# A change to a kernel

A Trainium2 kernel in raw Bass. Each change is traced through the code before it is run; then its result is given, and at the end why.

## The inputs

The reference program's inputs, by name, type and shape:

~~~text
x: float32 [8, 256, 128]
ctx_1024: float32 [8, 256, 128]
L0_attn_W_dkv: float32 [128, 32]
L0_attn_W_uk: float32 [32, 512]
L0_attn_W_uv: float32 [32, 512]
L0_attn_W_dq: float32 [128, 64]
L0_attn_W_uq: float32 [64, 512]
L0_attn_W_qr: float32 [64, 256]
L0_attn_W_kr: float32 [128, 32]
L0_attn_W_out: float32 [512, 128]
L0_attn_idx_wq: float32 [128, 256]
L0_attn_idx_wk: float32 [128, 64]
L0_attn_idx_w: float32 [4]
L0_attn_raw_delta: float32 [16]
L0_ffn_gate_w: float32 [8, 128]
L0_ffn_w1: float32 [8, 128, 512]
L0_ffn_b1: float32 [8, 512]
L0_ffn_w2: float32 [8, 512, 128]
L0_ffn_b2: float32 [8, 128]
~~~

## The kernel

This version passes the check below. Parts that the changes do not touch are left out, as marked.

~~~python
from contextlib import ExitStack
import numpy as np
import concourse.bass as bass
from concourse import mybir
from concourse.mybir import EngineType
ALU = mybir.AluOpType
ACT = mybir.ActivationFunctionType
F32 = mybir.dt.float32
BF16 = mybir.dt.bfloat16
U32 = mybir.dt.uint32
F32R = mybir.dt.float32r
I32 = mybir.dt.int32
AX = mybir.AxisListType.X
NB, L, DM = 8, 256, 128
NH, CKV, DR, DH, CQ = 8, 32, 32, 64, 64
# ... lines 16 to 18 left out
NE, FF = 8, 512
# ... lines 20 to 22 left out
SLOTS = TQ * FAR
SW = 96 + 4 * FAR
SCALE = (DH + DR) ** -0.5
EPS = 1e-5
TAKEN = -3.4e38
NS = 20
SCORES_AT = (5.5, 6, 7, 8, 9.5, 10.5, 11.5, 12.5)
# ... lines 30 to 38 stand in the diff
WB = B2_AT + DM
# ... lines 40 to 57 stand in the diff
                table[step + (s + late) // NS, (s + late) % NS] = n
    return at, gather, first, second
TILE_AT, GATHER_AT, SUM_AT, NORM_AT = plan()
def constants():
    c = {}
    p = np.arange(128)
    c["ident"] = np.eye(128)
# ... lines 65 to 70 left out
    half = DR // 2
# ... lines 72 to 104 left out
    for par in range(2):
# ... lines 106 to 109 left out
    c["expert_no"] = np.tile(np.arange(8.0), (128, 1))
# ... lines 111 to 117 left out
    def __init__(self, sem, per, lead=0):
        self.sem, self.per, self.lead = sem, per, lead
    def at(self, n, k):
        return (n + self.lead) * self.per + k
class Own:
    def __init__(self, eng, sig):
        self.eng, self.sig, self.n, self.k = eng, sig, 0, 0
    def batch(self, s, n):
        self.n = n
        if s < 0:
            assert self.k in (0, self.sig.per), (self.sig.sem.name, self.k, self.sig.per)
            self.k = 0
    def did(self, ins):
        ins.then_inc(self.sig.sem, 1)
        self.k += 1
        return self.k
    def wait(self, k):
        self.eng.wait_ge(self.sig.sem, self.sig.at(self.n, k))
# ... lines 136 to 140 left out
        self.n, self.par, self.half = n, par, half
        self.first, self.last = (isinstance(n, int) and n == k for k in (0, NB - 1))
# ... lines 143 to 147 left out
def build(nc, io, out):
    ctx = ExitStack()
    with ctx:
        sb = lambda name, shape, dt=F32: ctx.enter_context(nc.sbuf_tensor(name, shape, dt))
        pb = lambda name: ctx.enter_context(nc.psum_tensor(name, [128, 512], F32))
        def sig(name, per, lead=0):
            return Sig(ctx.enter_context(nc.semaphore(name)), per, lead)
        con = constants()
        cat, parts = {}, []
        at = 0
# ... lines 158 to 168 left out
        C = lambda name, rows=128: cst[0:rows, cat[name][0]:cat[name][1]]
        wkv = sb("wkv", [128, 64])
        x2 = sb("x2", [128, NB, 2, DM])
# ... lines 172 to 212 left out
        qall = sb("qall", [128, 2, L * NH])
# ... lines 214 to 223 left out
        xr, cn = sb("xr", [128, 2, 2, DM]), sb("cn", [128, 2, 2, DM])
# ... lines 225 to 237 left out
        v8, i8, f8 = sb("v8", [128, NB, 2, 8]), sb("i8", [128, 2, 8], U32), sb("f8", [128, 2, 8])
        hm, hot = sb("hm", [128, 2, 2, 2, NE]), sb("hot", [128, 2, NE], BF16)
        before, ones = sb("before", [128, 128], BF16), sb("ones", [128, 128], BF16)
        taken, place = sb("taken", [128, NE]), sb("place", [128, 2, 2, NE])
        qq, qs, slot = sb("qq", [128, 4, NE]), sb("qs", [128, 4]), sb("slot", [128, NB, 4], U32)
        most = max(NE * len(b) * L // 128 for b, _ in GROUPS)
        flag, upto, row0 = sb("flag", [128, most]), sb("upto", [128, most]), sb("row0", [128, NE])
        past, owner = sb("past", [1, MOST, NE]), sb("owner", [1, MOST])
        lrow = sb("lrow", [1, len(GROUPS), MOST], I32)
        x2T = sb("x2T", [128, L])
        acc = sb("acc", [128, 2, 2, DM])
# ... lines 249 to 254 stand in the diff
        bM = pb("bM")
        TURNED, LATENT, WEIGHED = 0, 256, 384
        bW = [pb("bW0"), pb("bW1")]
        bC = pb("bC")
        bH = pb("bH")
        bR = pb("bR")
# ... lines 261 to 266 left out
        d_out = [sig(f"d_out{i}", 16, 1) for i in range(2)]
# ... lines 268 to 307 left out
        own_vd, own_vf, own_ad = sig("own_vd", 12, 1), sig("own_vf", 6, 1), sig("own_ad", 1, 1)
        f_st, f_rs = sig("f_st", 1, 1), sig("f_rs", 1, 1)
        f_sum, f_root, f_ln, own_gf = sig("f_sum", 1), sig("f_root", 1), sig("f_ln", 2), sig("own_gf", 2)
        d_clear, d_sent = sig("d_clear", 0), sig("d_sent", 64)
        own_vl = sig("own_vl", 5)
        l_slot, own_vs = sig("l_slot", 1), sig("own_vs", 3)
        l_row = sig("l_row", 1)
        d_xs = [sig(f"d_xs{k}", 16) for k in range(NX)]
# ... lines 316 to 329 stand in the diff
                    return Inst(n, n % 2, n // 2) if 0 <= n < NB else None
                for s in range(NS):
                    def run(f, at_, k, lead):
                        for own, i in ((at_ + lead, batch(k)), (at_ + lead - NS, batch(k + 1))):
                            if i is not None and own >= 0:
                                if own == 0:
# ... lines 336 to 343 left out
                    run(stage_c, s, -1, LEAD_C)
                    run(stage_b, s, 0, 0)
                    run(stage_d, s, -2, LEAD_D)
                    part(0)
                    run(stage_b, s + 0.25, 0, 0)
                    run(stage_a, s + 0.5, 1, LEAD_A)
                    run(stage_c, s + 0.5, -1, LEAD_C)
# ... lines 351 to 382 stand in the diff
            for s_ in d_put + d_out:
                sp.sem_inc(s_.sem, s_.per * s_.lead)
            def load(group, count, pairs):
                for dst, src in pairs:
                    sp.dma_start(dst, src).then_inc(group.sem, 16)
                assert 16 * len(pairs) == count
# ... lines 389 to 401 left out
            sp.dma_start(xn[:, 0, :, :], io["x"][0].rearrange("(t p) d -> p t d", p=128)).then_inc(d_x[0].sem, 16)
# ... lines 403 to 410 left out
            def stage_a(s, i):
                if s == 2 and not i.last:
                    q = 1 - i.par
                    sp.wait_ge(a_full.sem, a_full.at(i.n - 1, 1))
                    sp.dma_start(xn[:, q, :, :], io["x"][i.n + 1].rearrange("(t p) d -> p t d", p=128)).then_inc(d_x[q].sem, 16)
                if s == 13:
                    row = slots_dram[i.par]
                    put = row[0:128 * FAR].rearrange("(p j) -> p j", j=FAR)
                    sp.wait_ge(a_slot.sem, a_slot.at(i.n, 2))
                    sp.dma_start(put, ja[:, :]).then_inc(d_put[i.par].sem, 16)
                    put = row[128 * FAR:].rearrange("(p j) -> p j", j=FAR)
                    sp.dma_start(put, jb[:, :]).then_inc(d_put[i.par].sem, 16)
                    sp.wait_ge(d_put[i.par].sem, d_put[i.par].at(i.half, 32))
                    sp.wait_ge(o_ready.sem, o_ready.at(i.n - 1, 6))
                    sp.dma_start(sidx[:, :], row.rearrange("(o n) -> o n", o=1).broadcast_to([128, (L - WIN) * FAR])).then_inc(d_idx[i.par].sem, 16)
            def stage_b(s, i):
                if s == 2:
                    sp.wait_ge(c_av.sem, c_av.at(i.n - 2, 2))
                    sp.dma_start(xr[:, i.par, :, :], io["x"][i.n].rearrange("(t p) d -> p t d", p=128)).then_inc(d_cx[i.par].sem, 16)
                    sp.dma_start(cn[:, i.par, :, :], io["ctx"][i.n].rearrange("(t p) d -> p t d", p=128)).then_inc(d_cx[i.par].sem, 16)
                if s == 3 and i.first:
                    sp.wait_ge(s_zero.sem, 4)
# ... lines 433 to 437 left out
            def stage_c(s, i):
                pass
            def stage_d(s, i):
                pass
            experts = {}
            def load_rows(g, k):
                t = tile_no(g, k)
                if t >= NX:
                    sp.wait_ge(t_flip.sem, t_flip.at(t - NX, 1))
                sp.dma_start(xs[:, t % NX, :], xs_dram[g][128 * k:128 * k + 128, :]).then_inc(d_xs[t % NX].sem, 16)
            def load_weights(g, k):
                t = tile_no(g, k)
                if k % 4 == 0:
                    for m, v in enumerate(four(nc, EngineType.SP, lrow[:, g, :], k, NE - 1)):
                        experts[g, k + m] = v
# ... lines 453 to 458 stand in the diff
                sp.dma_start(ys_dram[g][128 * k:128 * k + 128, :], ot[:, t % NO, :]).then_inc(d_ys[t % NO].sem, 16)
            def tile_list(g):
                sp.wait_ge(l_row.sem, l_row.at(g, 1))
                for k in range(NW - 1):
                    load_weights(g, k)
                sp.wait_ge(d_sent.sem, d_sent.at(GROUPS[g][0][-1], 64))
                for k in range(NX):
                    load_rows(g, k)
            def tile(g, k, q):
                n = GROUPS[g][1]
# ... lines 469 to 474 stand in the diff
                        store(g, k - 1)
            def collect(n):
                pass
            def summed(n):
                pass
# ... lines 480 to 486 stand in the diff
        def _(pool):
            for s_ in (own_ga, g_kv, g_q, g_spl, own_gc, r_k, r_q, r_v):
                pool.sem_inc(s_.sem, s_.per * s_.lead)
            nc.gpsimd.memset(kdn[:, :, 32:96], 0.0).then_inc(s_zero.sem, 1)
            nc.gpsimd.memset(cnm[:, :, :, :], 0.0).then_inc(s_zero.sem, 1)
            nc.gpsimd.memset(high[:, :], 0xFFFFF000).then_inc(s_zero.sem, 1)
# ... lines 493 to 495 left out
            TT = nc.gpsimd.tensor_tensor
# ... lines 497 to 499 left out
            def stage_a(s, i):
                oa.batch(s, i.n)
                if s == 6:
# ... lines 503 to 509 left out
                    oa.wait(b)
                    d = oa.did(TT(kg1[:, :, :], ktab[:, :, 32:64], rot_c[:, 2, :, :], ALU.mult))
                    e = oa.did(TT(kg2[:, :, :], ktab[:, :, 64:96], rot_s[:, 2, :, :], ALU.mult))
                    oa.wait(e)
                    TT(kdn[:, :, 96:128], kg1[:, :, :], kg2[:, :, :], ALU.add).then_inc(g_kv.sem, 1)
                if s in (7, 9):
# ... lines 516 to 519 left out
                    oa.wait(a)
# ... lines 521 to 552 left out
            def stage_b(s, i):
# ... lines 554 to 563 left out
            def stage_c(s, i):
# ... lines 565 to 580 left out
            def stage_d(s, i):
                pass
            def collect(n):
                g = GROUP_OF[n]
                if n >= NG:
                    pool.wait_ge(f_st.sem, f_st.at(n - NG, 1))
                if n == GROUPS[g][0][0]:
                    done = FIRST_TILE[g] + GROUPS[g][1]
                    for k in range(NO):
                        pool.wait_ge(d_ys[k].sem, 16 * ((done - k + NO - 1) // NO))
                for k in range(2):
                    for t in range(2):
                        nc.gpsimd.indirect_dma_start(
                            gb[:, n % NG, 2 * k + t, :], None, ys_dram[g][:, :],
                            bass.IndirectOffsetOnAxis(ap=slot[:, n, 2 * k + t:2 * k + t + 1], axis=0)).then_inc(d_g[n % NG].sem, 16)
            def tile_list(g):
                if g == 0:
                    pool.wait_ge(d_clear.sem, CLEARED)
                for n in GROUPS[g][0]:
                    pool.wait_ge(l_slot.sem, l_slot.at(n, 1))
                    pool.wait_ge(c_x2.sem, c_x2.at(n, 1))
                    for k in range(2):
                        for t in range(2):
                            nc.gpsimd.indirect_dma_start(
                                xs_dram[g][:, :], bass.IndirectOffsetOnAxis(ap=slot[:, n, 2 * k + t:2 * k + t + 1], axis=0),
                                x2[:, n, t, :], None).then_inc(d_sent.sem, 16)
            def tile(g, k, q):
                pass
            os_ = Own(pool, own_gf)
            def summed(n):
                p = n % 2
                pool.wait_ge(d_g[n % NG].sem, d_g[n % NG].at(n // NG, 64))
                pool.wait_ge(d_out[p].sem, d_out[p].at(n // 2 - 1, 16))
                os_.batch(-1, n)
                a = acc[:, p, :, :]
                rows = gb[:, n % NG, :, :].rearrange("p (r t) d -> p r t d", r=2)
                gates = v8[:, n, :, 0:2].rearrange("p t (r o) -> p r t o", o=1).broadcast_to([128, 2, 2, DM])
                os_.wait(os_.did(TT(rows, rows, gates, ALU.mult)))
                os_.wait(os_.did(TT(a, rows[:, 0, :, :], rows[:, 1, :, :], ALU.add)))
                TT(a, a, x2[:, n, :, :], ALU.add).then_inc(f_sum.sem, 1)
            def normed(n):
                p = n % 2
                pool.wait_ge(f_root.sem, f_root.at(n, 1))
# ... lines 624 to 630 stand in the diff
            for s_ in (a_full, g_full, s_full, m_full, c_full, c_av, r_full):
                pe.sem_inc(s_.sem, s_.per * s_.lead)
            MM = nc.tensor.matmul
            ident = C("ident")
            def flip(dst, src, n, lo=0):
                return MM(dst, src, ident[lo:lo + n, lo:lo + n], is_transpose=True, start=True, stop=True)
# ... lines 637 to 645 left out
            flip(bS[:, 128:136], gate[:, :], NE).then_inc(w_full.sem, 1)
            pe.wait_ge(w_free.sem, 3)
            for h in range(NH):
                lo = 64 * (h % 2)
# ... lines 650 to 653 left out
            for j in range(2):
                for h in range(j, NH, 2):
                    lo, r = 64 * j, 32 * j
# ... lines 657 to 661 left out
            MM(bG[:, 256:512], wdqT[:, :], wqr[:, :], start=True, stop=True).then_inc(w_full.sem, 1)
            pe.wait_ge(w_free.sem, 7)
            pe.wait_ge(d_late.sem, LATE)
            held = {}
            def emptied_r():
                if "retained" in held:
                    pe.wait_ge(c_ret.sem, c_ret.at(*held["retained"]))
                if "logits" in held:
                    pe.wait_ge(r_lg.sem, r_lg.at(held["logits"], 1))
                if "counts" in held:
                    pe.wait_ge(r_place.sem, r_place.at(held["counts"], 1))
                if "flip" in held:
                    pe.wait_ge(t_xt.sem, t_xt.at(held["flip"], 1))
                if "second" in held:
                    pe.wait_ge(t_out.sem, t_out.at(held["second"], 1))
                held.clear()
            def stage_a(s, i):
# ... lines 679 to 703 left out
                if s == 3:
                    pe.wait_ge(a_free.sem, a_free.at(i.n, 3))
                    both = bank(3), bank(4)
                    for c in range(2):
                        for r in range(2):
                            lo = 64 * r
# ... lines 710 to 713 left out
                if s == 4.5:
                    both = bank(5), bank(6)
                    for c in range(2):
                        for r in range(2):
                            lo = 64 * r
# ... lines 719 to 811 left out
            def stage_b(s, i):
# ... lines 813 to 835 left out
            def stage_c(s, i):
# ... lines 837 to 901 left out
                if s == 17:
                    w = bank("tokens")
                    pe.wait_ge(c_x2.sem, c_x2.at(i.n, 1))
                    for t in range(2):
                        last = flip(w[:, 128 * t:128 * t + 128], x2[:, i.n, t, :], 128)
                    full(last)
            def stage_d(s, i):
                if s == 0:
                    pe.wait_ge(c_freeA.sem, c_freeA.at(i.n, C_BY.count("A")))
                    emptied_r()
                    for t in range(2):
# ... lines 913 to 919 stand in the diff
                    MM(bR[:, 24:32], ones[:, :], hot[:, 0, :], start=False, stop=True, skip_group_check=True)
                    MM(bR[:, 16:24], before[:, :], hot[:, 0, :], start=True, stop=True, skip_group_check=True)
                    MM(bR[:, 32:40], ones[:, :], hot[:, 0, :], start=True, stop=False, skip_group_check=True)
                    MM(bR[:, 32:40], ones[:, :], hot[:, 1, :], start=False, stop=True, skip_group_check=True).then_inc(r_full.sem, 1)
# ... lines 924 to 977 stand in the diff
                act.sem_inc(s_.sem, s_.per * s_.lead)
            AC = nc.scalar.activation
            copy = nc.scalar.copy
            act.wait_ge(d_delta.sem, DELTA)
            AC(dl[:, 1, :], dl[:, 0, :], ACT.Exp, scale=-1.0).then_inc(s_sin.sem, 1)
            act.wait_ge(s_dl.sem, 1)
            AC(dl[:, 4, :], dl[:, 2, :], ACT.Sin).then_inc(s_sin.sem, 1)
            AC(dl[:, 5, :], dl[:, 3, :], ACT.Sin).then_inc(s_sin.sem, 1)
# ... lines 986 to 1006 left out
            def stage_a(s, i):
                p = i.par
                full = lambda u: act.wait_ge(a_full.sem, a_full.at(i.n, u + 1))
                free = lambda ins: ins.then_inc(a_free.sem, 1)
# ... lines 1011 to 1068 left out
            def stage_b(s, i):
# ... lines 1070 to 1072 left out
                if s == int(s):
                    if s < NT:
# ... lines 1075 to 1077 left out
                        AC(pp[:, s % 2, 0:w], bS[:, 0:w] if s < T0 else pp[:, s % 2, :], ACT.Exp, scale=1.0 if s < T0 else -1.0,
                           bias=nmx[:, s % 2:s % 2 + 1], accum_out=lsum[:, s % 2:s % 2 + 1]).then_inc(s_exp.sem, 1)
# ... lines 1080 to 1097 left out
            def rsqrt_start(i, k):
# ... lines 1099 to 1101 left out
                AC(lnv[:, 2, :], lnv[:, 1, :], ACT.Exp, scale=-0.5).then_inc(ln_rs.sem, 1)
            def stage_c(s, i):
                full = lambda use: act.wait_ge(c_full.sem, c_full.at(i.n, C_AT[use] + 1))
                free = lambda ins: ins.then_inc(c_freeA.sem, 1)
# ... lines 1106 to 1115 left out
                if s in (9, 14):
# ... lines 1117 to 1119 left out
                    copy(rT[:, 128 * t:128 * t + 128], bR[:, 256 + 128 * t:384 + 128 * t]).then_inc(c_ret.sem, 1)
# ... lines 1121 to 1128 left out
                if s == 17:
                    full("tokens")
                    act.wait_ge(r_full.sem, r_full.at(i.n - 1, 1))
                    free(copy(x2T[:, :], bC[:, 0:256]))
            od = Own(act, own_ad)
            def stage_d(s, i):
                if s == 0:
                    act.wait_ge(r_lg.sem, r_lg.at(i.n, 1))
                    AC(ex[:, :, :], lg[:, :, :], ACT.Exp).then_inc(r_ex.sem, 1)
# ... lines 1138 to 1144 stand in the diff
                        act.wait_ge(t_second.sem, t_second.at(t - 2, 1))
                    w = first_bank(g, t)
                    for f in range(4):
                        last = AC(ht[:, t % 2, f, :], w[:, 128 * f:128 * f + 128], ACT.Relu,
                                  bias=wt[:, t % NW, FF + f:FF + f + 1])
                    last.then_inc(t_h.sem, 1)
            def collect(n):
                pass
            def summed(n):
                act.wait_ge(f_st.sem, f_st.at(n, 1))
                od.batch(-1, n)
                od.wait(od.did(AC(fln[:, 1, :], fln[:, 0, :], ACT.Ln)))
# ... lines 1157 to 1163 stand in the diff
            for s_ in (own_va, g_top, r_ks, r_qs, top_a, top_b, a_slot, o_ready, g_out, s_max, s_rec, s_nrm, c_freeV, ln_st, own_vc,
                       c_x1, c_x2, r_lg, r_m, r_place, own_vd, own_vf, f_st, ln_root):
                dve.sem_inc(s_.sem, s_.per * s_.lead)
            TT, TS, STT = nc.vector.tensor_tensor, nc.vector.tensor_scalar, nc.vector.scalar_tensor_tensor
            prep = Own(dve, s_prep)
            def link(ins):
                prep.wait(prep.did(ins))
# ... lines 1171 to 1177 left out
            TS(dl[:, 3, :], dl[:, 1, :], -np.pi, None, ALU.mult).then_inc(s_dl.sem, 1)
# ... lines 1179 to 1192 left out
            TT(rs, rs, rt, ALU.add).then_inc(s_rot.sem, 1)
# ... lines 1194 to 1200 left out
            nc.vector.tensor_copy(before[:, :], C("before"))
# ... lines 1202 to 1236 left out
            def stage_a(s, i):
# ... lines 1238 to 1261 left out
            def stage_b(s, i):
# ... lines 1263 to 1306 left out
            def moments(own, y, stats, m, ln, done):
                for t in range(2):
                    k = own.did(nc.vector.bn_stats(stats[:, t, :], y[:, t, :]))
                own.wait(k)
                settled()
                for t in range(2):
                    k = own.did(nc.vector.bn_aggr(m[:, t, :], stats[:, t, :]))
                own.wait(k)
                TS(ln[:, 0, :], m[:, :, 1], EPS, None, ALU.add).then_inc(done.sem, 1)
            def root(own, ln, done):
                own.wait(own.did(STT(ln[:, 3, :], ln[:, 2, :], -0.5, ln[:, 0, :], ALU.mult, ALU.mult)))
                own.wait(own.did(TT(ln[:, 4, :], ln[:, 3, :], ln[:, 2, :], ALU.mult)))
                STT(ln[:, 5, :], ln[:, 4, :], 1.5, ln[:, 2, :], ALU.add, ALU.mult).then_inc(done.sem, 1)
# ... lines 1320 to 1324 left out
            def stage_c(s, i):
                p = i.par
                full = lambda use: dve.wait_ge(c_full.sem, c_full.at(i.n, C_AT[use] + 1))
                free = lambda ins: ins.then_inc(c_freeV.sem, 1)
# ... lines 1329 to 1368 left out
            od, of = Own(dve, own_vd), Own(dve, own_vf)
            def over_experts(r):
                return mx2[:, r, :].rearrange("p (t o) -> p t o", o=1).broadcast_to([128, 2, NE])
            def router(i):
                dve.wait_ge(r_ex.sem, r_ex.at(i.n, 1))
                k = od.did(nc.vector.tensor_reduce(mx2[:, 1, :], ex[:, :, :], AX, ALU.add))
                od.wait(k)
                k = od.did(nc.vector.reciprocal(mx2[:, 2, :], mx2[:, 1, :]))
                od.wait(k)
                k = od.did(TT(pr8[:, :, :], ex[:, :, :], over_experts(2), ALU.mult))
                for t in range(2):
                    od.wait(k)
                    settled()
                    m = od.did(nc.vector.max(v8[:, i.n, t, :], pr8[:, t, :]))
                for t in range(2):
                    od.wait(m)
                    settled()
                    k = od.did(nc.vector.max_index(i8[:, t, :], v8[:, i.n, t, :], pr8[:, t, :]))
# ... lines 1387 to 1397 stand in the diff
                if s == 0:
                    dve.wait_ge(r_full.sem, r_full.at(i.n, 1))
                    k = od.did(nc.vector.tensor_reduce(mx2[:, 0, :], bR[:, 0:16].rearrange("p (t e) -> p t e", t=2), AX, ALU.max))
                    od.wait(k)
# ... lines 1402 to 1408 stand in the diff
                                  since.rearrange("p (o e) -> p o e", o=1).broadcast_to([128, 2, NE]), ALU.add))
                    od.wait(k)
                    TT(taken[:, :], bR[:, 32:40], since, ALU.add).then_inc(r_place.sem, 1)
            ol, os_ = Own(dve, own_vl), Own(dve, own_vs)
            def tile_list(g):
                ol.batch(-1, g)
                batches = GROUPS[g][0]
                dve.wait_ge(r_place.sem, r_place.at(batches[-1], 1))
                n = NE * len(batches) * L // 128
                each = lambda ap: ap.rearrange("p (e r) -> p e r", e=NE)
                k = ol.did(TT(each(flag[:, 0:n]), taken[:, :].rearrange("p (e o) -> p e o", o=1).broadcast_to([128, NE, n // NE]),
                              each(C(f"row_start{len(batches)}")), ALU.is_gt))
                ol.wait(k)
                k = ol.did(nc.vector.tensor_tensor_scan(upto[:, 0:n], flag[:, 0:n], flag[:, 0:n], 0.0, ALU.add, ALU.max))
                ol.wait(k)
                ends = each(upto[:, 0:n])[:, :, n // NE - 1]
                k = ol.did(TS(row0[:, 1:NE], ends[:, 0:NE - 1], 128.0, None, ALU.mult))
                ol.wait(k)
                for b in batches:
                    os_.batch(-1, b)
                    base = row0[:, :].rearrange("p (o e) -> p o e", o=1).broadcast_to([128, 2, NE])
                    k = os_.did(TT(place[:, b % 2, :, :], place[:, b % 2, :, :], base, ALU.add))
                    os_.wait(k)
                    k = os_.did(TT(qq[:, :, :].rearrange("p (r t) e -> p r (t e)", r=2),
                                   hm[:, b % 2, :, :, :].rearrange("p r t e -> p r (t e)"),
                                   place[:, b % 2, :, :].rearrange("p (o t) e -> p o (t e)", o=1).broadcast_to([128, 2, 2 * NE]), ALU.mult))
                    os_.wait(k)
                    k = os_.did(nc.vector.tensor_reduce(qs[:, :], qq[:, :, :], AX, ALU.add))
                    os_.wait(k)
                    nc.vector.tensor_copy(slot[:, b, :], qs[:, :]).then_inc(l_slot.sem, 1)
                    dve.wait_ge(l_slot.sem, l_slot.at(b, 1))
                ends_row = each(upto[0:1, 0:n])[:, :, n // NE - 1:n // NE].rearrange("p e o -> p o e")
                k = ol.did(TT(past[:, :, :], ends_row.broadcast_to([1, MOST, NE]),
                              C("tile_row", 1).rearrange("p (t e) -> p t e", e=NE), ALU.is_le))
                ol.wait(k)
                k = ol.did(nc.vector.tensor_reduce(owner[:, :], past[:, :, :], AX, ALU.add))
                ol.wait(k)
                TS(lrow[:, g, :], owner[:, :], NE - 1.0, None, ALU.min).then_inc(l_row.sem, 1)
            def tile(g, k, q):
                n = GROUPS[g][1]
                if q == 1 and k >= -2 and k + 2 < n:
                    t = tile_no(g, k + 2)
                    dve.wait_ge(t_flip.sem, t_flip.at(t, 1))
                    if t >= 2:
                        dve.wait_ge(t_first.sem, t_first.at(t - 2, 1))
                    w = bR[:, 128:256] if g < ALONE else (bS, bM)[t % 2][:, 0:128]
                    nc.vector.tensor_copy(xt[:, t % 2, :], w).then_inc(t_xt.sem, 1)
                if q == 1 and 0 <= k < n:
                    t = tile_no(g, k)
                    dve.wait_ge(t_second.sem, t_second.at(t, 1))
                    if t >= NO:
                        dve.wait_ge(d_ys[t % NO].sem, d_ys[t % NO].at(t // NO - 1, 16))
                    w = (bR if g < ALONE else bW[t % 2])[:, 0:128]
                    TT(ot[:, t % NO, :], w, wt[:, t % NW, B2_AT:], ALU.add).then_inc(t_out.sem, 1)
            def collect(n):
# ... lines 1464 to 1475 stand in the diff
_INS = ["x", "ctx_1024"] + ["L0_attn_" + n for n in (
    "W_dkv", "W_uk", "W_uv", "W_dq", "W_uq", "W_qr", "W_kr", "W_out", "idx_wq", "idx_wk", "idx_w", "raw_delta",
)] + ["L0_ffn_gate_w"]
def kernel(**inputs):
    import concourse.bacc as bacc
    from concourse.bass_utils import run_bass_kernel_spmd
    nc = bacc.Bacc("TRN2", target_bir_lowering=False, num_devices=1)
    arrays, io = {}, {}
    for name in _INS:
# ... lines 1485 to 1487 left out
        io[short] = nc.dram_tensor("in_" + name, a.shape, mybir.dt.from_np(a.dtype), kind="ExternalInput").ap()
# ... lines 1489 to 1494 left out
    io["experts"] = nc.dram_tensor("in_experts", packed.shape, F32, kind="ExternalInput").ap()
# ... lines 1496 to 1499 left out
~~~

## The check

Each version is built for the chip and then run in the instruction-level simulator with its race detector on. The run must end, and the outputs must be finite and agree with the reference within bounds. A version can fail by a data race, a semaphore race, a deadlock, NaN or inf, wrong values, a read of memory that it has not written, or a refusal by the build. The simulator fills memory that was never written with NaN and refuses most reads of bytes that still belong to an earlier tile.

## Change 1, to the kernel above

~~~diff
--- before.py
+++ after.py
@@ -30,9 +30,11 @@
 LEAD_A, LEAD_C, LEAD_D = 2, 2, 4
 def most_tiles(batches):
     return (2 * len(batches) * L + NE * 127) // 128
-GROUPS = tuple((b, most_tiles(b)) for b in ((0,), (1, 2), (3, 4), (5, 6), (7,)))
-GROUP_OF = [next(g for g, (b, _) in enumerate(GROUPS) if n in b) for n in range(NB)]
-FIRST_TILE = [sum(n for _, n in GROUPS[:g]) for g in range(len(GROUPS))]
+GROUPS = tuple((b, most_tiles(b)) for b in ((0,), (1, 2), (3, 4), (5, 6)))
+DENSE = NB - 1
+GROUP_OF = [next(g for g, (b, _) in enumerate(GROUPS) if n in b) for n in range(DENSE)]
+FIRST_TILE = [sum(n for _, n in GROUPS[:g]) for g in range(len(GROUPS) + 1)]
+TILES = FIRST_TILE[-1]
 ALONE = 3
 NX, NW, NO, NG = 4, 4, 3, 2
 W2_AT, B2_AT = FF + FF // 128, 2 * FF + FF // 128
@@ -40,18 +42,19 @@
 MOST = 16
 TILE_SLOTS = (0, 2, 4, 5, 8, 10, 13, 15, 17)
 LIST_SLOT, FIRST_SLOT = 2, 6
+END_SLOTS = (0, 1, 2, 3, 7, 8, 9, 9.5, 10, 11, 11.5, 12, 13, 13.5, 14, 15, 15.5, 16, 17, 17.5, 18, 19)
 def plan():
-    at, free = {}, [(step, s) for step in range(2, NB) for s in TILE_SLOTS] + [(NB, s) for s in range(NS + 4)]
-    for g, (batches, most) in enumerate(GROUPS[:-1]):
+    at, free = {}, [(step, s) for step in range(2, NB) for s in TILE_SLOTS] + [(NB, s) for s in END_SLOTS]
+    for g, (batches, most) in enumerate(GROUPS):
         for k in range(-2, most + 1):
-            here = next(p for p in free if p >= (batches[-1] + 2, FIRST_SLOT if batches[-1] + 2 < NB else 4))
+            here = next(p for p in free if p >= (batches[-1] + 2, FIRST_SLOT))
             free.remove(here)
             at[here] = (g, k)
     ends = {g: here for here, (g, k) in at.items()}
     gather, first, second = {}, {}, {}
-    for n in range(NB):
+    for n in range(DENSE):
         g = GROUP_OF[n]
-        if g in ends and ends[g][0] < NB or g == 2:
+        if g < ALONE:
             step, s = ends[g]
             s += 2 + 4 * (n - GROUPS[g][0][0])
             for table, late in ((gather, 0), (first, 3), (second, 4)):
@@ -249,6 +252,8 @@
         zt = acc[:, :, :, :].rearrange("p n t d -> p (n t d)")
         xs, xt = sb("xs", [128, NX, DM]), sb("xt", [128, 2, 128])
         wt, ht = sb("wt", [128, NW, WB]), sb("ht", [128, 2, 4, 128])
+        hs = qall[:, 1 - DENSE % 2, :].rearrange("p (u f c) -> p u f c", u=2, f=4)
+        accd, gg = xr[:, 1 - DENSE % 2, :, :], sb("gg", [128, 2, NE])
         ot, gb = sb("ot", [128, NO, DM]), sb("gb", [128, NG, 4, DM])
         fst, fmv, fln = sb("fst", [128, 2, 6]), sb("fmv", [128, 2, 2]), sb("fln", [128, 6, 2])
         bG, bS = pb("bG"), pb("bS")
@@ -316,14 +321,16 @@
         d_ys = [sig(f"d_ys{k}", 16) for k in range(NO)]
         d_g = [sig(f"d_g{k}", 64) for k in range(NG)]
         d_wt = [sig(f"d_wt{k}", 16) for k in range(NW)]
+        e_first, e_h, e_second, e_out = (sig(n, k) for n, k in (("e_first", 2), ("e_h", 2), ("e_second", 1), ("e_out", 1)))
+        own_ve, r_gate, e_ln = sig("own_ve", 0), sig("r_gate", 1), sig("e_ln", 1)
         t_flip, t_xt, t_first, t_h, t_second, t_out = (
             sig(n, 1) for n in ("t_flip", "t_xt", "t_first", "t_h", "t_second", "t_out"))
         def tile_no(g, k):
             return FIRST_TILE[g] + k
         def first_bank(g, t):
             return bH if g < ALONE else (bH, bG)[t % 2]
-        def program(stage_a, stage_b, stage_c, stage_d, tile_list, tile, collect, summed, normed):
-            listed = {GROUPS[g][0][-1] + 2: g for g in range(len(GROUPS) - 1)}
+        def program(stage_a, stage_b, stage_c, stage_d, tile_list, tile, collect, summed, normed, dense, dense_end):
+            listed = {GROUPS[g][0][-1] + 2: g for g in range(len(GROUPS))}
             for step in range(-2, NB + 1):
                 def batch(k):
                     n = step + k
@@ -351,32 +358,26 @@
                     run(stage_d, s + 0.5, -2, LEAD_D)
                     run(stage_b, s + 0.75, 0, 0)
                     part(1)
+                    if (step, s + 0.5) in TILE_AT:
+                        tile(*TILE_AT[step, s + 0.5], 0)
+                        tile(*TILE_AT[step, s + 0.5], 1)
                     if (step, s) in GATHER_AT:
                         collect(GATHER_AT[step, s])
                     if (step, s) in SUM_AT:
                         summed(SUM_AT[step, s])
                     if (step, s) in NORM_AT:
                         normed(NORM_AT[step, s])
-            for s in range(NS, NS + 4):
-                if (NB, s) in TILE_AT:
-                    tile(*TILE_AT[NB, s], 0)
-                    tile(*TILE_AT[NB, s], 1)
-            g = len(GROUPS) - 1
-            tile_list(g)
-            late = [n for n in range(NB) if n not in GATHER_AT.values()]
-            for n in late[:NG]:
-                collect(n)
-            for k in range(-2, GROUPS[g][1] + 1):
-                tile(g, k, 0)
-                tile(g, k, 1)
-                if k in (2, 5):
-                    summed(late[k // 3])
-                if k in (4, 7):
-                    normed(late[k // 3 - 1])
-            for n in late[NG:]:
-                collect(n)
-                summed(n)
-                normed(n)
+            late = [n for n in range(DENSE) if GROUP_OF[n] == ALONE]
+            for e in range(NE + 1):
+                dense(e)
+                if e == 1:
+                    for n in late:
+                        collect(n)
+                if e in (4, 6):
+                    summed(late[e // 2 - 2])
+                if e in (5, 7):
+                    normed(late[e // 2 - 2])
+            dense_end()
         block = ctx.enter_context(nc.Block())
         @block.sync
         def _(sp):
@@ -453,6 +454,13 @@
                 if t >= NW:
                     sp.wait_ge(t_out.sem, t_out.at(t - NW, 1))
                 sp.dma_start(wt[:, t % NW, :], io["experts"][bass.ds(experts[g, k], 1), :, :].rearrange("o p c -> p (o c)")).then_inc(d_wt[t % NW].sem, 16)
+            def load_expert(e):
+                t = TILES + e
+                if e < NW:
+                    sp.wait_ge(t_out.sem, t_out.at(t - NW, 1))
+                else:
+                    sp.wait_ge(e_out.sem, e_out.at(e - NW, 1))
+                sp.dma_start(wt[:, t % NW, :], io["experts"][e]).then_inc(d_wt[t % NW].sem, 16)
             def store(g, k):
                 t = tile_no(g, k)
                 sp.wait_ge(t_out.sem, t_out.at(t, 1))
@@ -469,6 +477,8 @@
                 if q == 0:
                     if k >= 0 and k + NW - 1 < n:
                         load_weights(g, k + NW - 1)
+                    elif g == ALONE and k + NW - 1 >= n:
+                        load_expert(k + NW - 1 - n)
                     if k >= 0 and k + NX < n:
                         load_rows(g, k + NX)
                     if 0 <= k - 1 < n:
@@ -480,7 +490,13 @@
             def normed(n):
                 sp.wait_ge(f_ln.sem, f_ln.at(n, 2))
                 sp.dma_start(out[n].rearrange("(t p) d -> p t d", p=128), acc[:, n % 2, :, :]).then_inc(d_out[n % 2].sem, 16)
-            program(stage_a, stage_b, stage_c, stage_d, tile_list, tile, collect, summed, normed)
+            def dense(e):
+                if 0 < e and e + NW - 1 < NE:
+                    load_expert(e + NW - 1)
+            def dense_end():
+                sp.wait_ge(e_ln.sem, e_ln.at(0, 2))
+                sp.dma_start(out[DENSE].rearrange("(t p) d -> p t d", p=128), accd[:, :, :]).then_inc(d_out[DENSE % 2].sem, 16)
+            program(stage_a, stage_b, stage_c, stage_d, tile_list, tile, collect, summed, normed, dense, dense_end)
             for s_ in d_out:
                 sp.wait_ge(s_.sem, s_.at(NB // 2 - 1, 16))
         @block.gpsimd
@@ -624,7 +640,11 @@
                 for t in range(2):
                     nc.gpsimd.tensor_scalar(acc[:, p, t, :], acc[:, p, t, :], fmv[:, t, 0:1], fln[:, 5, t:t + 1],
                                             ALU.subtract, ALU.mult).then_inc(f_ln.sem, 1)
-            program(stage_a, stage_b, stage_c, stage_d, tile_list, tile, collect, summed, normed)
+            def dense(e):
+                pass
+            def dense_end():
+                pass
+            program(stage_a, stage_b, stage_c, stage_d, tile_list, tile, collect, summed, normed, dense, dense_end)
             assert (oa.k, oc.k) == (own_ga.per, own_gc.per), ("own_ga", oa.k, own_ga.per)
         @block.tensor
         def _(pe):
@@ -913,7 +933,7 @@
                         last = MM(bR[:, 8 * t:8 * t + 8], x2T[:, 128 * t:128 * t + 128], gateT[:, :], start=True, stop=True)
                     last.then_inc(r_full.sem, 1)
                     held["logits"] = i.n
-                if s == 2:
+                if s == 2 and i.n != DENSE:
                     pe.wait_ge(r_m.sem, r_m.at(i.n, 1))
                     emptied_r()
                     MM(bR[:, 24:32], before[:, :], hot[:, 1, :], start=True, stop=False, skip_group_check=True)
@@ -924,54 +944,97 @@
                     held["counts"] = i.n
             def tile_list(g):
                 pass
+            def turn_rows(g, k):
+                t = tile_no(g, k)
+                pe.wait_ge(d_xs[t % NX].sem, d_xs[t % NX].at(t // NX, 16))
+                if g < ALONE:
+                    if k < 2:
+                        emptied_r()
+                    w = bR[:, 128:256]
+                    held["flip"] = t
+                else:
+                    w = (bS, bM)[t % 2][:, 0:128]
+                    if t >= 2:
+                        pe.wait_ge(t_xt.sem, t_xt.at(t - 2, 1))
+                flip(w, xs[:, t % NX, :], 128).then_inc(t_flip.sem, 1)
+            def first(g, k):
+                t = tile_no(g, k)
+                pe.wait_ge(t_xt.sem, t_xt.at(t, 1))
+                pe.wait_ge(d_wt[t % NW].sem, d_wt[t % NW].at(t // NW, 16))
+                if t >= 1:
+                    pe.wait_ge(t_h.sem, t_h.at(t - 1 if g < ALONE or t - 1 < FIRST_TILE[ALONE] else t - 2, 1))
+                w = first_bank(g, t)
+                for f in range(4):
+                    last = MM(w[:, 128 * f:128 * f + 128], wt[:, t % NW, 128 * f:128 * f + 128], xt[:, t % 2, :],
+                              start=True, stop=True)
+                last.then_inc(t_first.sem, 1)
+            def second(g, k):
+                t = tile_no(g, k)
+                pe.wait_ge(t_h.sem, t_h.at(t, 1))
+                if g < ALONE:
+                    emptied_r()
+                    w = bR
+                    held["second"] = t
+                else:
+                    w = bW[t % 2]
+                    if t >= 2:
+                        pe.wait_ge(t_out.sem, t_out.at(t - 2, 1))
+                for f in range(4):
+                    last = MM(w[:, 0:128], ht[:, t % 2, f, :], wt[:, t % NW, W2_AT + 128 * f:W2_AT + 128 * f + 128],
+                              start=(f == 0), stop=(f == 3))
+                last.then_inc(t_second.sem, 1)
             def tile(g, k, q):
                 n = GROUPS[g][1]
-                if q == 0 and 0 <= k < n:
-                    t = tile_no(g, k)
-                    pe.wait_ge(t_h.sem, t_h.at(t, 1))
-                    if g < ALONE:
-                        emptied_r()
-                        w = bR
-                        held["second"] = t
+                if g < ALONE:
+                    if q == 0 and 0 <= k < n:
+                        second(g, k)
+                    if q == 0 and k + 2 < n:
+                        turn_rows(g, k + 2)
+                    if q == 1 and 0 <= k + 1 < n:
+                        first(g, k + 1)
+                else:
+                    if q == 0 and 0 <= k + 1 < n:
+                        first(g, k + 1)
+                    if q == 0 and k + 2 < n:
+                        turn_rows(g, k + 2)
+                    if q == 1 and 0 <= k < n:
+                        second(g, k)
+            def dense(e):
+                if e < NE:
+                    t = TILES + e
+                    pe.wait_ge(d_wt[t % NW].sem, d_wt[t % NW].at(t // NW, 16))
+                    for half in range(2):
+                        if e == 0:
+                            pe.wait_ge(t_h.sem, t_h.at(TILES - 1, 1))
+                        else:
+                            pe.wait_ge(e_h.sem, e_h.at(e - 1, half + 1))
+                        w = (bH, bG)[half]
+                        for f in range(2):
+                            lo = 256 * half + 128 * f
+                            last = MM(w[:, 256 * f:256 * f + 256], wt[:, t % NW, lo:lo + 128], x2T[:, :], start=True, stop=True)
+                        last.then_inc(e_first.sem, 1)
+                if e >= 1:
+                    u = e - 1
+                    t = TILES + u
+                    pe.wait_ge(e_h.sem, e_h.at(u, 2))
+                    if u < 2:
+                        pe.wait_ge(t_out.sem, t_out.at(TILES - 1, 1))
                     else:
-                        w = bW[t % 2]
-                        if t >= 2:
-                            pe.wait_ge(t_out.sem, t_out.at(t - 2, 1))
-                    for f in range(4):
-                        last = MM(w[:, 0:128], ht[:, t % 2, f, :], wt[:, t % NW, W2_AT + 128 * f:W2_AT + 128 * f + 128],
-                                  start=(f == 0), stop=(f == 3))
-                    last.then_inc(t_second.sem, 1)
-                if q == 0 and k + 2 < n:
-                    t = tile_no(g, k + 2)
-                    pe.wait_ge(d_xs[t % NX].sem, d_xs[t % NX].at(t // NX, 16))
-                    if g < ALONE:
-                        if k < 0:
-                            emptied_r()
-                        w = bR[:, 128:256]
-                        held["flip"] = t
-                    else:
-                        w = (bS, bM)[t % 2][:, 0:128]
-                        if t >= 2:
-                            pe.wait_ge(t_xt.sem, t_xt.at(t - 2, 1))
-                    flip(w, xs[:, t % NX, :], 128).then_inc(t_flip.sem, 1)
-                if q == 1 and 0 <= k + 1 < n:
-                    t = tile_no(g, k + 1)
-                    pe.wait_ge(t_xt.sem, t_xt.at(t, 1))
-                    pe.wait_ge(d_wt[t % NW].sem, d_wt[t % NW].at(t // NW, 16))
-                    if t >= 1:
-                        pe.wait_ge(t_h.sem, t_h.at(t - 1 if g < ALONE or t - 1 < FIRST_TILE[ALONE] else t - 2, 1))
-                    w = first_bank(g, t)
-                    for f in range(4):
-                        last = MM(w[:, 128 * f:128 * f + 128], wt[:, t % NW, 128 * f:128 * f + 128], xt[:, t % 2, :],
-                                  start=True, stop=True)
-                    last.then_inc(t_first.sem, 1)
+                        pe.wait_ge(e_out.sem, e_out.at(u - 2, 1))
+                    for r in range(2):
+                        for f in range(4):
+                            last = MM(bW[u % 2][:, 128 * r:128 * r + 128], hs[:, u % 2, f, 128 * r:128 * r + 128],
+                                      wt[:, t % NW, W2_AT + 128 * f:W2_AT + 128 * f + 128], start=(f == 0), stop=(f == 3))
+                    last.then_inc(e_second.sem, 1)
+            def dense_end():
+                pass
             def collect(n):
                 pass
             def summed(n):
                 pass
             def normed(n):
                 pass
-            program(stage_a, stage_b, stage_c, stage_d, tile_list, tile, collect, summed, normed)
+            program(stage_a, stage_b, stage_c, stage_d, tile_list, tile, collect, summed, normed, dense, dense_end)
         @block.scalar
         def _(act):
             for s_ in (a_free, a_soft, own_aa, s_exp, m_out, c_freeA, c_ret, ln_rs, own_ac, r_ex, own_ad, f_rs):
@@ -1138,7 +1201,7 @@
             def tile_list(g):
                 pass
             def tile(g, k, q):
-                if q == 1 and 0 <= k + 1 < GROUPS[g][1]:
+                if q == (1 if g < ALONE else 0) and 0 <= k + 1 < GROUPS[g][1]:
                     t = tile_no(g, k + 1)
                     act.wait_ge(t_first.sem, t_first.at(t, 1))
                     if t >= 2:
@@ -1157,7 +1220,21 @@
                 AC(fln[:, 2, :], fln[:, 1, :], ACT.Exp, scale=-0.5).then_inc(f_rs.sem, 1)
             def normed(n):
                 pass
-            program(stage_a, stage_b, stage_c, stage_d, tile_list, tile, collect, summed, normed)
+            def dense(e):
+                if e < NE:
+                    if e >= 2:
+                        act.wait_ge(e_second.sem, e_second.at(e - 2, 1))
+                    t = TILES + e
+                    for half in range(2):
+                        act.wait_ge(e_first.sem, e_first.at(e, half + 1))
+                        w = (bH, bG)[half]
+                        for f in range(2):
+                            b = FF + 2 * half + f
+                            last = AC(hs[:, e % 2, 2 * half + f, :], w[:, 256 * f:256 * f + 256], ACT.Relu, bias=wt[:, t % NW, b:b + 1])
+                        last.then_inc(e_h.sem, 1)
+            def dense_end():
+                summed(DENSE)
+            program(stage_a, stage_b, stage_c, stage_d, tile_list, tile, collect, summed, normed, dense, dense_end)
             assert oa.k == own_aa.per and oc.k == own_ac.per, (oa.k, oc.k)
         @block.vector
         def _(dve):
@@ -1387,11 +1464,26 @@
                 od.wait(k)
                 k = od.did(nc.vector.tensor_copy(f8[:, :, :], i8[:, :, :]))
                 od.wait(k)
+                if i.n == DENSE:
+                    gates(i, k)
+                    return
                 for r in range(2):
                     k = od.did(TT(hm[:, i.par, r, :, :], C("expert_no").rearrange("p (o e) -> p o e", o=1).broadcast_to([128, 2, NE]),
                                   f8[:, :, r:r + 1].broadcast_to([128, 2, NE]), ALU.is_equal))
                 od.wait(k)
                 TT(hot[:, :, :], hm[:, i.par, 0, :, :], hm[:, i.par, 1, :, :], ALU.add).then_inc(r_m.sem, 1)
+            oe = Own(dve, own_ve)
+            def gates(i, k):
+                for r in range(2):
+                    k = oe.did(TT(hm[:, i.par, r, :, :], C("expert_no").rearrange("p (o e) -> p o e", o=1).broadcast_to([128, 2, NE]),
+                                  f8[:, :, r:r + 1].broadcast_to([128, 2, NE]), ALU.is_equal))
+                oe.wait(k)
+                for t in range(2):
+                    k = oe.did(TS(gg[:, t, :], hm[:, i.par, 0, t, :], v8[:, i.n, t, 0:1], None, ALU.mult))
+                oe.wait(k)
+                for t in range(2):
+                    last = STT(gg[:, t, :], hm[:, i.par, 1, t, :], v8[:, i.n, t, 1:2], gg[:, t, :], ALU.mult, ALU.add)
+                last.then_inc(r_gate.sem, 1)
             def stage_d(s, i):
                 p = i.par
                 od.batch(s, i.n)
@@ -1402,7 +1494,7 @@
                     TT(lg[:, :, :], bR[:, 0:16].rearrange("p (t e) -> p t e", t=2), over_experts(0), ALU.subtract).then_inc(r_lg.sem, 1)
                 if s == 1:
                     router(i)
-                if s == 3:
+                if s == 3 and i.n != DENSE:
                     dve.wait_ge(r_full.sem, r_full.at(i.n, 2))
                     since = C("nothing") if i.n == GROUPS[GROUP_OF[i.n]][0][0] else taken[:, :]
                     k = od.did(TT(place[:, p, :, :], bR[:, 16:32].rearrange("p (t e) -> p t e", t=2),
@@ -1464,12 +1556,39 @@
                 pass
             def summed(n):
                 dve.wait_ge(f_sum.sem, f_sum.at(n, 1))
+                summed_rows(n, acc[:, n % 2, :, :])
+            def summed_rows(n, rows):
                 of.batch(-1, n)
-                moments(of, acc[:, n % 2, :, :], fst, fmv, fln, f_st)
+                moments(of, rows, fst, fmv, fln, f_st)
             def normed(n):
                 dve.wait_ge(f_rs.sem, f_rs.at(n, 1))
                 root(of, fln, f_root)
-            program(stage_a, stage_b, stage_c, stage_d, tile_list, tile, collect, summed, normed)
+            def dense(e):
+                if e == 0:
+                    dve.wait_ge(r_gate.sem, r_gate.at(0, 1))
+                if e < NE:
+                    t = TILES + e
+                    dve.wait_ge(d_wt[t % NW].sem, d_wt[t % NW].at(t // NW, 16))
+                    for r in range(2):
+                        before_ = x2[:, DENSE, r, :] if e == 0 else accd[:, r, :]
+                        k = oe.did(STT(accd[:, r, :], wt[:, t % NW, B2_AT:], gg[:, r, e:e + 1], before_, ALU.mult, ALU.add))
+                    oe.wait(k)
+                if e >= 1:
+                    u = e - 1
+                    dve.wait_ge(e_second.sem, e_second.at(u, 1))
+                    for r in range(2):
+                        k = oe.did(STT(accd[:, r, :], bW[u % 2][:, 128 * r:128 * r + 128], gg[:, r, u:u + 1], accd[:, r, :], ALU.mult, ALU.add))
+                    oe.wait(k)
+                    dve.sem_inc(e_out.sem, 1)
+            def dense_end():
+                dve.wait_ge(f_ln.sem, f_ln.at(DENSE - 1, 2))
+                summed_rows(DENSE, accd[:, :, :])
+                dve.wait_ge(f_rs.sem, f_rs.at(DENSE, 1))
+                root(of, fln, f_root)
+                dve.wait_ge(f_root.sem, f_root.at(DENSE, 1))
+                for r in range(2):
+                    TS(accd[:, r, :], accd[:, r, :], fmv[:, r, 0:1], fln[:, 5, r:r + 1], ALU.subtract, ALU.mult).then_inc(e_ln.sem, 1)
+            program(stage_a, stage_b, stage_c, stage_d, tile_list, tile, collect, summed, normed, dense, dense_end)
             assert ov.k == own_va.per and oc.k == own_vc.per, (ov.k, oc.k)
 WEIGHTS, OUT_WEIGHTS, DELTA, LATE, TABLES = 16 * 6, 16 * 2, 16 * 2, 16 * 5, 16 * 2
 CLEARED = 16 * sum((n + 3) // 4 for _, n in GROUPS)
~~~

### Trace

1. Hunks in order.
   - Constants: GROUPS drops batch 7; DENSE = 7; FIRST_TILE gains an end; TILES.
   - `plan()`: END_SLOTS, GATHER/SUM/NORM only for g < 3.
   - Buffers: `hs` aliases qall, `accd` aliases xr, new `gg`.
   - Semaphores: e_first, e_h, e_second, e_out, own_ve, r_gate, e_ln.
   - `program`: half-slot tiles, `dense` loop, `dense_end`.
   - SP: `load_expert` into wt, output 7 on d_out[1].
   - PE: counts skipped for 7; tile split into turn_rows/first/second, reordered for g = 3; dense matmuls on bH, bG, bW.
   - ACT: relu in q 0 for g = 3; dense relu.
   - DVE: `gates`, dense sums, final norm.

2. Plan numbers. most_tiles gives 1528//128 = 11 for one batch and 2040//128 = 15 for two. FIRST_TILE = 0, 11, 26, 41, 56, so TILES = 56. Group 0 takes 14 slots from (2,8) to (3,17). Group 1 takes 18 from (4,8): 5 + 9 + 4, ending (6,5). Group 2 takes 5 in step 6, 9 in step 7 and (8,0..3). Does group 3 fit? It needs k = -2..15, 18 slots from (8,6); END_SLOTS from 7 on are 7, 8, 9, 9.5, 10, 11, 11.5, 12, 13, 13.5, 14, 15, 15.5, 16, 17, 17.5, 18, 19, exactly 18. Half slots run after `part(1)`, so k stays ascending.

3. Does `tile_list(3)` at (8,2) collide with group 2's tail? SP loads weights for t = 41..43, waiting on t_out of 37..39, that is k = 11..13, whose slots are at or before (8,1). Rows wait on t_flip of 37..40; the flip of 40 is issued at k = 12, slot (8,0). The store of k = 13 sits in slot (8,2) and is not needed for t_out 39, which needs the store of 36. No cycle.

4. Group 3 tile order. Tile k: PE q 0 does first(k+1), turn_rows(k+2); ACT q 0 relu(k+1); PE q 1 second(k); DVE q 1 xt(k+2), out(k). At k = -2 only tile 41 is flipped, into bM; DVE copies it. At k = -1 first(41) waits t_xt 41 and t_h 40 and writes bG; relu 41 waits t_second 39. At k = 0 first(42) into bH waits t_h 40, second(41) waits t_h 41. At k = 14 only second(55) remains. Each wait names work earlier in program order, or in the same part on an engine not waiting back. For g < 3, `k < 2` on the flipped tile equals the old `k < 0`.

5. Expert loads. SP at k = 12..15 calls load_expert(0..3), t = 56..59, waiting t_out 52..55, that is k = 11..14. Dense e = 1..4 loads 4..7 after e_out(0..3). d_wt slot 0 at t = 56 waits 14*16 + 16 = 240, fifteen loads (0, 4, ..., 56). Is a slot overwritten while read? e_out(u) follows e_second(u), which follows the relus reading the bias, and both DVE sums. Closed by `oe.wait(k)` before `dve.sem_inc(e_out.sem, 1)`.

6. Gates for batch 7. stage_d runs at (8,16..19). stage_d makes 9 `od` increments for batch 7, not 12; would the assert in `Own.batch` fire? Only at a later batch, and 7 is the last. r_m, r_place and the second r_full increment disappear with their waiters: tile_list's last is r_place(6), and the PE and DVE blocks are both guarded by `i.n != DENSE`. `gates` writes hm[:, 1], last read by tile_list(3) for batch 5 on DVE at (8,2). own_ve has per 0 and no batch call, so waits are the running k. gg is written wholly by TS, then STT after `oe.wait(k)`; r_gate reaches 1 and dense(0) waits 1.

7. Aliases. `hs` is qall[:, 0], 2048 columns as 2*4*256. Stage B of batch 7 ends in step 7, and ACT's first hs write waits e_first(0), a PE instruction after every PE read of qall; the Trainium skill's tensor page states that matmuls start and complete in program order. `accd` is xr[:, 0], batch 6's residual; SP reloads xr only for existing batches, so nothing lands there. Its stage C readers stand in lines left out; x2 of batches 6 and 7 derives from them before DVE can see r_gate. dense(0) writes accd from x2[:, 7] without reading accd, so no unwritten bytes are read. x2 was finished before the tokens flip, logits and r_full.

8. PE dense. e = 0: t_h(55) frees bH and bG since ACT is FIFO; x2T is complete because stage_d waited c_freeA for batch 7. Half 0 writes bH with chunks 0, 1, half 1 bG with 2, 3; each is 2*256 fp32 = 2048 bytes, one bank. e = 1: half 0 waits e_h(0,1) = 1, half 1 waits 2; then second(0) waits e_h(0,2) and t_out(55) and writes bW0. e = 3: second(2) waits e_out(0) = 1 before bW0 again. start on the r = 1 group clears bits over the bank, but the r = 0 group has ended; the PSUM page of the Trainium skill says only bits, not data, are cleared.

9. ACT and DVE dense. ACT e waits e_second(e-2) before hs[e%2]; PE issues that in dense(e-1). Chunk 2*half+f and bias FF+2*half+f match W1's columns. DVE adds b2*gate and then bW*gate, each pair closed by `oe.wait`, so accd's read after write is covered. The second STT has one PSUM input and one SBUF input, legal. At e = 8 only u = 7 runs. For e = 4: SP load 4 waits e_out(0), DVE dense(1) waits e_second(0), PE dense(1) needs only experts 0 and 1: no cycle.

10. Late batches 5, 6. collect(5) waits d_ys up to 56 stores: 19, 19, 18; the last store is at k = 15. summed(5) at e = 4, normed at 5, summed(6) at 6, normed at 7: on every engine in that order. ACT blocked in summed(6) waits for DVE after dense(6), which needs PE second(5) and e_h already issued. It clears. summed(6) waits d_out[0] for batch 4, sent in step 8.

11. dense_end. DVE waits f_ln 6*2+2 = 14, seven batches of Pool, so fmv and fln are free. `of` makes 4 + 2 = 6 increments, its per. ACT summed(7) waits f_st(7), `od` makes its 1. f_root 8 is reached by DVE itself. Two TS raise e_ln to 2; SP waits 0*1+2 = 2. Could output 7 share d_out[1] with output 5 in flight and meet a wait early? The last wait is (3+1)*16+16 = 80, lead plus all four outputs, and only both completions reach it; the earlier wait of 48 was passed before output 5 was issued.

12. gg adds 64 bytes per partition; lrow shrinks by one group. Left-out lines (part, C banks) decide nothing found here.

13. No fault followed to a failure. The riskiest new accesses are accd in xr and the wt reuse; r_gate with its stage C chain closes the first and `oe.wait(k)` before e_out the second. The forecast is a pass, with doubt left on unseen stage C bank use and readers of xr.

Verdict before the run: it passes the check (chance of passing: 82 in 100).

### Result

The version passed the check. It also gave the right result on a Trainium2 chip.

## Why change 1 passed

A near version failed with a data race:

~~~text
RaceCondition: Single-core race (core 0)
WRITE(fmv) without proper synchronization with prior op READ(fmv) which is Pool instruction #451, but this WRITE is only synchronized with Pool instructions through #450.
Prior Instruction I-2241 :  PL TensorScalarPtr wait:S[f_root]>=7 out=[dt.float32@acc_set:[[512, 128], [1, 128]]] in=[dt.float32@acc_set:[[512, 128], [1, 128]], dt.float32@fmv_set:[[4, 128], [1, 1]], dt.float32@fln_set+10:[[12, 128], [1, 1]]] op0=AluOpType.subtract reverse0=False op1=AluOpType.mult reverse1=False apply_transpose=False is_tensor_scalar_addr=False is_scalar_tensor_tensor=False is_tensor_tensor_scan=False negate_second_output=False  update:S[f_ln]++1
[cut]
~~~

From that version to this one:

~~~diff
--- before.py
+++ after.py
@@ -1582,4 +1582,5 @@
                     dve.sem_inc(e_out.sem, 1)
             def dense_end():
+                dve.wait_ge(f_ln.sem, f_ln.at(DENSE - 1, 2))
                 summed_rows(DENSE, accd[:, :, :])
                 dve.wait_ge(f_rs.sem, f_rs.at(DENSE, 1))
~~~

The place most likely to break is `dense_end` on DVE. `summed_rows(DENSE, …)` reuses `fmv` and `fln`, which Pool reads in `normed(6)` through `fmv[:, t, 0:1]` and `fln[:, 5, t:t + 1]`.

For batches 0 to 6, `dve.wait_ge(f_sum.sem, f_sum.at(n, 1))` gives the order: Pool issues the `f_sum` increment of batch n after `normed(n - 1)`. Batch 7 has no Pool sum, and `summed_rows` carries no such wait. The line `dve.wait_ge(f_ln.sem, f_ln.at(DENSE - 1, 2))` replaces it: 6·2 + 2 = 14, two Pool increments for each of seven batches.

The near version lacks only that line. Its message names the Pool reader: `S[f_root]>=7` is batch 6, and `fln_set+10` is 5·2 + 0, so t = 0. The writer is not named by instruction; it is likely the `bn_aggr` into `fmv` in `moments`. "Through #450" is likely the last Pool instruction seen through `f_sum` of batch 6. The later wait on `f_rs` comes after that write.

The rule comes from the code and the message: a compute engine's rewrite of a shared buffer must be ordered after the last reader on each other engine. The near version on the chip: not run.

The trace in hindsight. Step 11 decided it: "DVE waits f_ln 6*2+2 = 14, seven batches of Pool, so fmv and fln are free" is exactly what the near version lacks. The tile slots, the wait values 240 and 80, the store counts 19, 19, 18 and the six `of` increments all recount as written. Step 13 ranked `accd` and the `wt` reuse as riskiest; the near run shows the `fmv` reuse was at least as exposed. Step 7 rested on left-out stage C lines for the readers of `xr` and the origin of `x2`, and step 3 on the left-out place where `tile_list` is called. The passing run settles those doubts for the simulator, and the right result on the chip is a separate run.

To carry over. When a change moves one batch off the path whose semaphore ordered reuse of shared scratch, list the last reader of each scratch buffer on other engines and find the wait that now covers it before the first rewrite.
